# A change to a kernel

A Trainium2 kernel in Tile for eight cores. Each change is traced through the code before it is run; then its result is given, and at the end why.

## The reference

~~~python
import numpy as np
import jax
import jax.numpy as jnp
def _softmax(x, axis=-1):
    return jax.nn.softmax(x, axis=axis)
def _gelu(x):
    return jax.nn.gelu(x, approximate=True)
def _silu(x):
    return jax.nn.silu(x)
def _sigmoid(x):
    return jax.nn.sigmoid(x)
def _layernorm(x, axis=-1, eps=1e-05):
    m = jnp.mean(x, axis=axis, keepdims=True)
    v = jnp.var(x, axis=axis, keepdims=True)
    return (x - m) / jnp.sqrt(v + eps)
def _scatter_add(tgt, idx, src, axis=0):
    return tgt.at[idx].add(src)
def _segment_sum(src, seg, n):
    return jax.ops.segment_sum(src, seg, n)
kernel_name = 'mk_prb_d1_jaxref_r8_384e9b'
def setup_float32(seed: int=0):
    np.random.seed(seed)
    _w = jnp.asarray
    def _L0_attn_setup():
        import math
        import jax, jax.numpy as jnp
        import numpy as np
        B, N, D = (4, 512, 128)
        H, M = (16, 64)
        HD = D // H
        EPS = 1e-06
        def favor_features(data, proj):
            hd = data.shape[-1]
            m = proj.shape[0]
            dn = data / math.sqrt(hd)
            norm_sq = 0.5 * jnp.sum(dn * dn, axis=-1, keepdims=True)
            comb = jnp.einsum('bhnd,md->bhnm', dn, proj) - norm_sq
            comb = comb - jnp.max(comb, axis=-1, keepdims=True)
            return jnp.exp(comb) / math.sqrt(m) + EPS
        key = jax.random.key(0)
        ks = jax.random.split(key, 6)
        x = jax.random.normal(ks[0], (B, N, D), dtype=jnp.float32)
        qkv_w = jax.random.normal(ks[1], (3 * D, D), dtype=jnp.float32) * (1.0 / math.sqrt(D))
        qkv_b = jnp.zeros((3 * D,), dtype=jnp.float32)
        proj_w = jax.random.normal(ks[2], (D, D), dtype=jnp.float32) * (1.0 / math.sqrt(D))
        proj_b = jnp.zeros((D,), dtype=jnp.float32)
        pm = jax.random.normal(ks[3], (M, HD), dtype=jnp.float32)
        pm = pm / jnp.linalg.norm(pm, axis=-1, keepdims=True)
        return {'x': x, 'qkv_w': qkv_w, 'qkv_b': qkv_b, 'proj_w': proj_w, 'proj_b': proj_b, 'projection_matrix': pm}
    _L0_attn_in = _L0_attn_setup()
    def _L0_ffn_setup():
        import jax, jax.numpy as jnp
        import numpy as np
        E = 8
        D = 128
        H = 256
        TOP_K = 2
        key = jax.random.key(0)
        k_x, k_g, k_w1, k_w2 = jax.random.split(key, 4)
        B, S = (4, 256)
        inp = {'input': jax.random.normal(k_x, (B, S, D), dtype=jnp.float32), 'Wg': jax.random.normal(k_g, (D, E), dtype=jnp.float32) * 0.02, 'W1': jax.random.normal(k_w1, (E, D, H), dtype=jnp.float32) * 0.02, 'b1': jnp.zeros((E, H), dtype=jnp.float32), 'W2': jax.random.normal(k_w2, (E, H, D), dtype=jnp.float32) * 0.02, 'b2': jnp.zeros((E, D), dtype=jnp.float32)}
        return inp
    _L0_ffn_in = _L0_ffn_setup()
    _d = {'L0_attn_x': _L0_attn_in['x'], 'L0_attn_qkv_w': _L0_attn_in['qkv_w'], 'L0_attn_qkv_b': _L0_attn_in['qkv_b'], 'L0_attn_proj_w': _L0_attn_in['proj_w'], 'L0_attn_proj_b': _L0_attn_in['proj_b'], 'L0_attn_projection_matrix': _L0_attn_in['projection_matrix'], 'L0_ffn_Wg': _L0_ffn_in['Wg'], 'L0_ffn_W1': _L0_ffn_in['W1'], 'L0_ffn_b1': _L0_ffn_in['b1'], 'L0_ffn_W2': _L0_ffn_in['W2'], 'L0_ffn_b2': _L0_ffn_in['b2']}
    _x0 = _d['L0_attn_x']
    _d['L0_attn_x'] = jax.random.normal(jax.random.fold_in(jax.random.key(0), 1), (8, 1024, 128), dtype=_x0.dtype)
    del _x0
    return _d
def reference_float32(L0_attn_x, L0_attn_qkv_w, L0_attn_qkv_b, L0_attn_proj_w, L0_attn_proj_b, L0_attn_projection_matrix, L0_ffn_Wg, L0_ffn_W1, L0_ffn_b1, L0_ffn_W2, L0_ffn_b2):
    def _L0_attn_ref(x, qkv_w, qkv_b, proj_w, proj_b, projection_matrix):
        import math
        import jax, jax.numpy as jnp
        import numpy as np
        B, N, D = (4, 512, 128)
        H, M = (16, 64)
        HD = D // H
        EPS = 1e-06
        def favor_features(data, proj):
            hd = data.shape[-1]
            m = proj.shape[0]
            dn = data / math.sqrt(hd)
            norm_sq = 0.5 * jnp.sum(dn * dn, axis=-1, keepdims=True)
            comb = jnp.einsum('bhnd,md->bhnm', dn, proj) - norm_sq
            comb = comb - jnp.max(comb, axis=-1, keepdims=True)
            return jnp.exp(comb) / math.sqrt(m) + EPS
        b, n, d = x.shape
        qkv = x @ qkv_w.T + qkv_b
        qkv = qkv.reshape(b, n, 3, H, HD)
        qkv = jnp.transpose(qkv, (2, 0, 3, 1, 4))
        q, k, v = (qkv[0], qkv[1], qkv[2])
        q_p = favor_features(q, projection_matrix)
        k_p = favor_features(k, projection_matrix)
        kv = jnp.einsum('bhnm,bhnv->bhmv', k_p, v)
        out = jnp.einsum('bhnm,bhmv->bhnv', q_p, kv)
        k_sum = jnp.sum(k_p, axis=2)
        normalizer = jnp.einsum('bhnm,bhm->bhn', q_p, k_sum)[..., None]
        out = out / (normalizer + EPS)
        out = jnp.transpose(out, (0, 2, 1, 3)).reshape(b, n, d)
        return out @ proj_w.T + proj_b
    def _L0_ffn_ref(input, Wg, W1, b1, W2, b2):
        import jax, jax.numpy as jnp
        import numpy as np
        E = 8
        D = 128
        H = 256
        TOP_K = 2
        logits = jnp.einsum('bsd,de->bse', input, Wg)
        probs = jax.nn.softmax(logits, axis=-1)
        top_vals, top_idx = jax.lax.top_k(probs, TOP_K)
        top_vals = top_vals / jnp.sum(top_vals, axis=-1, keepdims=True)
        onehot = jax.nn.one_hot(top_idx, E, dtype=input.dtype)
        mask = jnp.sum(onehot, axis=2)
        scores = jnp.sum(onehot * top_vals[..., None], axis=2)
        xm = input[None] * jnp.moveaxis(mask, -1, 0)[..., None]
        h = jnp.einsum('ebsd,edh->ebsh', xm, W1) + b1[:, None, None, :]
        h = jax.nn.relu(h)
        y = jnp.einsum('ebsh,ehd->ebsd', h, W2) + b2[:, None, None, :]
        out = jnp.sum(y * jnp.moveaxis(scores, -1, 0)[..., None], axis=0)
        return out
    x = L0_attn_x
    xn = _layernorm(x, axis=-1)
    x = x + _L0_attn_ref(xn, L0_attn_qkv_w, L0_attn_qkv_b, L0_attn_proj_w, L0_attn_proj_b, L0_attn_projection_matrix) + _L0_ffn_ref(xn, L0_ffn_Wg, L0_ffn_W1, L0_ffn_b1, L0_ffn_W2, L0_ffn_b2)
    return x
_drawn_inputs = setup_float32
def setup_float32(seed=0):
    import zlib
    import numpy as np
    out = dict(_drawn_inputs(seed))
    spreads = {'L0_attn_qkv_b': (0.0, 0.1),
     'L0_attn_proj_b': (0.0, 0.1),
     'L0_ffn_b1': (0.0, 0.538),
     'L0_ffn_b2': (0.0, 0.1)}
    factors = {'L0_attn_projection_matrix': 8.0}
    for name, (base, spread) in spreads.items():
        noise = np.random.default_rng([zlib.crc32(name.encode()), seed]).standard_normal(out[name].shape)
        drawn = base * np.exp(spread * noise) if base else spread * noise
        out[name] = jnp.asarray(drawn.astype(out[name].dtype))
    for name, factor in factors.items():
        out[name] = (out[name] * factor).astype(out[name].dtype)
    return out
def setup_inputs():
    return {k: jnp.asarray(v).astype(jnp.bfloat16) for k, v in setup_float32(0).items()}
def reference(**inputs):
    out = reference_float32(**{k: v.astype(jnp.float32) for k, v in inputs.items()})
    return jax.tree.map(lambda v: v.astype(jnp.bfloat16), out)
~~~

## The kernel

This version passes the check below. Lines that stand in the diff are not repeated here, as marked.

~~~python
import math
import ml_dtypes
import numpy as np
from concourse import bass, mybir
from concourse.libnrt import PhysicalAddress, get_dma_mask_from_physical, logical_to_physical_core_id
BF = mybir.dt.bfloat16
F32 = mybir.dt.float32
ALU = mybir.AluOpType
ACT = mybir.ActivationFunctionType
AX = mybir.AxisListType
PSUM = bass.MemoryType.PSUM
# ... lines 12 to 18 stand in the diff
def _constants():
# ... lines 20 to 48 stand in the diff
        at[k] = (n, n + v.shape[1])
        n += v.shape[1]
        parts.append(v)
    return at, np.concatenate(parts, 1).astype(ml_dtypes.bfloat16)
def kernel(tc, ins, outs):
    nc = tc.nc
    out = outs[0]
# ... lines 56 to 207 stand in the diff
        d8 = wp.tile([128, T, 8], F32, name="d8")
        nc.vector.tensor_tensor(out=d8[:], in0=lg[:], in1=top[:, :, 0:1].broadcast_to([128, T, 8]), op=ALU.subtract)
        e8 = wp.tile([128, T, 8], F32, name="e8")
        nc.scalar.activation(out=e8[:], in_=d8[:], func=ACT.Exp)
        k8 = wp.tile([128, T, 8], F32, name="k8")
        nc.vector.tensor_tensor(out=k8[:], in0=lg[:], in1=top[:, :, 1:2].broadcast_to([128, T, 8]), op=ALU.is_ge)
        nc.vector.tensor_tensor(out=k8[:], in0=k8[:], in1=e8[:], op=ALU.mult)
        z8 = wp.tile([128, T], F32, name="z8")
        nc.vector.tensor_reduce(out=z8[:], in_=k8[:], op=ALU.add, axis=AX.X)
        nc.vector.reciprocal(out=z8[:], in_=z8[:])
        s8 = wp.tile([128, T, 8], BF, name="s8")
        nc.vector.tensor_tensor(out=s8[:], in0=k8[:], in1=z8[:].unsqueeze(2).broadcast_to([128, T, 8]), op=ALU.mult)
        sT_ps = psm.tile([64, 128], BF, name="sT_ps", tag="m")
        nc.tensor.transpose(sT_ps[:], s8[:].rearrange("p t e -> p (t e)"), ident)
# ... lines 222 to 266 stand in the diff
                    stop=True,
# ... lines 268 to 385 stand in the diff
            for arm in tc.SwitchCoreId([mybir.EngineType.Pool, mybir.EngineType.SP]):
                rank = arm.logical % 8
                base = arm.logical - rank
                n4 = arm.node_id_4
                me = arm.pa.phys
                dst = logical_to_physical_core_id(base, n4, trn_type="TRN2")
                pa = PhysicalAddress.from_phys(dst)
                if not rank:
                    cc.wait_entry_barrier(synchronizes=[every[:]])
                for k, (t0, n) in enumerate(CHUNKS):
                    fs = slice(t0 * 128, (t0 + n) * 128)
                    if rank:
                        cc.remote_dma(
                            every[:, rank, fs], y[:].rearrange("p t d -> p (t d)")[:, fs], remote_sem=cc.sems[k],
                            pid=pa.pnc, routing_id=pa.rid, dma_engine_mask=get_dma_mask_from_physical(me, dst),
                        )
                    else:
                        total = 0
                        for r in range(1, 8):
                            ph = logical_to_physical_core_id(base + r, n4, trn_type="TRN2")
                            total += bin(get_dma_mask_from_physical(ph, dst)).count("1")
                        cc.wait_inc(cc.sems[k], total, acquire=[every[:, :, fs]])
                        nc.sync.dma_start(out=ov[:, 0, fs], in_=y[:].rearrange("p t d -> p (t d)")[:, fs])
                        nc.sync.dma_start(out=ov[:, 1:8, fs], in_=every[:, 1:8, fs])
~~~

## The check

Each version is built for the chip and then run in the instruction-level simulator with its race detector on. The run must end, and the outputs must be finite and agree with the reference within bounds. A version can fail by a data race, a semaphore race, a deadlock, NaN or inf, wrong values, a read of memory that it has not written, or a refusal by the build. The simulator fills memory that was never written with NaN and refuses most reads of bytes that still belong to an earlier tile. Tile gives a tile its slot at its first write; tiles of one tag take their slots in the order in which the code first writes them, while other ready work may be reordered; a deadlock over slots is found when the kernel is built.

## Change 1, to the kernel above

~~~diff
--- before.py
+++ after.py
@@ -12,7 +12,8 @@
 T = 8
 EPS = 1e-6
 LN_EPS = 1e-5
-ACT_EXPERTS = (0, 1, 2, 3)
+ACT_EXPERTS = (0, 1, 2, 3, 4, 5)
+DVE_EXPERTS = (6, 7)
 CHUNKS = ((0, 4), (4, 4))
 def input_shard_spec():
     return {"L0_attn_x": (("core_a", "core_b", "hbm"), None, None)}
@@ -20,29 +21,19 @@
     p = np.arange(128)
     cols = {}
     cols["ident"] = np.eye(128)
+    blk = np.zeros((128, 16))
+    blk[p, p // 8] = 1.0
+    cols["pmask"] = blk
     cols["neg"] = -np.eye(128)
-    m = np.eye(128)
-    m[127, :] = -1.0
-    m[:, 127] = 0.0
-    cols["center"] = m
-    blk = np.zeros((128, 8))
-    blk[p, (p // 8) % 8] = 1.0
-    cols["pmask"] = blk
-    ind = np.zeros((128, 4, 128))
-    for q in range(0, 128, 8):
-        jj = (q % 64) // 8
-        ind[q, jj // 2, (jj % 2) * 64 : (jj % 2) * 64 + 64] = -1.0
-    cols["ind"] = ind.reshape(128, 512)
-    pair = np.zeros((128, 16))
-    for hh in range(2):
-        pair[hh * 64 : hh * 64 + 64, hh * 8 : hh * 8 + 8] = 1.0
-    cols["pair"] = pair
+    ind = np.zeros((128, 2, 128))
+    for h in range(16):
+        a = (h % 4) // 2
+        ind[8 * h, a, (h % 2) * 64 : (h % 2) * 64 + 64] = -1.0
+    cols["ind"] = ind.reshape(128, 256)
     tm = np.zeros((128, 8))
     tm[np.arange(64), np.arange(64) // 8] = 1.0
     cols["tmask"] = tm
-    one = np.zeros((128, 128))
-    one[0, 127] = 1.0
-    cols["row127"] = one
+    cols["tie"] = np.tile((np.arange(8) * -1e-6)[None, :], (128, 8))
     at, parts = {}, []
     n = 0
     for k, v in cols.items():
@@ -56,152 +47,140 @@
     x_in = ins["L0_attn_x"]
     at, cval = _constants()
     cdram = nc.inline_tensor(cval, name="consts_bf16")
-    tie = np.tile((np.arange(8) * -1e-6).astype(np.float32)[None, :], (128, 8))
-    tdram = nc.inline_tensor(tie.astype(np.float32), name="consts_tie")
     sdram = nc.dram_tensor("scores_bounce", [64, 128], BF)
+    W1, Wg = ins["L0_ffn_W1"], ins["L0_ffn_Wg"]
     with (
         tc.tile_pool(name="const", bufs=1) as cp,
         tc.tile_pool(name="work", bufs=1) as wp,
         tc.tile_pool(name="fpool", bufs=3) as fp,
         tc.tile_pool(name="small", bufs=4) as sp,
-        tc.tile_pool(name="ps_sc", bufs=2, space=PSUM) as psc,
-        tc.tile_pool(name="ps_h", bufs=2, space=PSUM) as psh,
+        tc.tile_pool(name="ps_big", bufs=1, space=PSUM) as psb,
         tc.tile_pool(name="ps_kv", bufs=1, space=PSUM) as pskv,
         tc.tile_pool(name="ps_m", bufs=1, space=PSUM) as psm,
     ):
         nc.scalar.preload_act_table_set("natural_log_exp_and_others")
         x = wp.tile([128, T, 128], BF, name="x")
         xv = x_in[0, :, :].rearrange("(p t) d -> p t d", t=T)
-        nc.sync.dma_start(out=x[:, 0:4, :], in_=xv[:, 0:4, :])
-        nc.sync.dma_start(out=x[:, 4:8, :], in_=xv[:, 4:8, :])
+        for h in range(2):
+            nc.sync.dma_start(out=x[:, 4 * h : 4 * h + 4, :], in_=xv[:, 4 * h : 4 * h + 4, :])
         C = cp.tile([128, cval.shape[1]], BF, name="C")
         nc.scalar.dma_start(out=C[:], in_=cdram[:, :])
         cc_ = lambda k: C[:, at[k][0] : at[k][1]]
-        wq = cp.tile([128, 3, 128], BF, name="wq")
-        nc.scalar.dma_start(out=wq[:], in_=ins["L0_attn_qkv_w"][:, :].rearrange("(c o) d -> o c d", o=128))
-        bq = cp.tile([128, 3], BF, name="bq")
-        nc.scalar.dma_start(out=bq[:], in_=ins["L0_attn_qkv_b"][:].rearrange("(c o) -> o c", o=128))
         pm = cp.tile([64, 8], BF, name="pm")
         nc.scalar.dma_start(out=pm[:], in_=ins["L0_attn_projection_matrix"][:, :])
-        tiec = cp.tile([128, 64], F32, name="tiec")
-        nc.sync.dma_start(out=tiec[:], in_=tdram[:, :])
+        wq = cp.tile([128, 3, 128], BF, name="wq")
+        nc.sync.dma_start(out=wq[:], in_=ins["L0_attn_qkv_w"][:, :].rearrange("(c o) d -> o c d", o=128))
+        bq = cp.tile([128, 3], BF, name="bq")
+        nc.sync.dma_start(out=bq[:], in_=ins["L0_attn_qkv_b"][:].rearrange("(c o) -> o c", o=128))
+        wgraw = cp.tile([128, 2, 8], BF, name="wgraw")
+        nc.sync.dma_start(out=wgraw[:, 0, :], in_=Wg[:, :])
+        nc.sync.dma_start(out=wgraw[:, 1, :], in_=Wg[127:128, :].broadcast_to([128, 8]))
         w1raw = cp.tile([128, 8, 256], BF, name="w1raw")
-        nc.sync.dma_start(out=w1raw[:], in_=ins["L0_ffn_W1"][:, :, :].rearrange("e d h -> d e h"))
-        wgraw = cp.tile([128, 8], BF, name="wgraw")
-        nc.sync.dma_start(out=wgraw[:], in_=ins["L0_ffn_Wg"][:, :])
-        b1r = cp.tile([1, 2048], BF, name="b1r")
-        nc.sync.dma_start(out=b1r[:], in_=ins["L0_ffn_b1"][:, :].flatten().rearrange("(o n) -> o n", o=1))
+        nc.sync.dma_start(out=w1raw[:], in_=W1[:, :, :].rearrange("e d h -> d e h"))
+        w1last = cp.tile([128, 8, 256], BF, name="w1last")
+        nc.sync.dma_start(
+            out=w1last[:], in_=W1[:, 127:128, :].rearrange("e d h -> d e h").broadcast_to([128, 8, 256])
+        )
+        wp_raw = cp.tile([128, 128], BF, name="wp_raw")
+        nc.sync.dma_start(out=wp_raw[:], in_=ins["L0_attn_proj_w"][:, :])
         w2 = cp.tile([128, 16, 128], BF, name="w2")
-        nc.gpsimd.dma_start(out=w2[:], in_=ins["L0_ffn_W2"][:, :, :].rearrange("e (c h) d -> h (e c) d", h=128))
-        wp_raw = cp.tile([128, 128], BF, name="wp_raw")
-        nc.gpsimd.dma_start(out=wp_raw[:], in_=ins["L0_attn_proj_w"][:, :])
+        nc.sync.dma_start(out=w2[:], in_=ins["L0_ffn_W2"][:, :, :].rearrange("e (c h) d -> h (e c) d", h=128))
         b2rep = cp.tile([64, 128], BF, name="b2rep")
         for t in range(T):
-            nc.gpsimd.dma_start(out=b2rep[t * 8 : t * 8 + 8, :], in_=ins["L0_ffn_b2"][:, :])
+            nc.sync.dma_start(out=b2rep[t * 8 : t * 8 + 8, :], in_=ins["L0_ffn_b2"][:, :])
         b2blk = cp.tile([65, T, 128], BF, name="b2blk")
-        pb = cp.tile([1, 128], BF, name="pb")
-        nc.gpsimd.dma_start(out=pb[:], in_=ins["L0_attn_proj_b"][:].rearrange("(o n) -> o n", o=1))
+        nc.sync.dma_start(
+            out=b2blk[64:65, :, :], in_=ins["L0_attn_proj_b"][:].unsqueeze(0).unsqueeze(0).broadcast_to([1, T, 128])
+        )
         ident = cc_("ident")
-        mhalf = cp.tile([128, T], F32, name="mhalf")
-        nc.gpsimd.memset(mhalf[:], -0.5)
-        kvblk = cp.tile([128, 8, 32], BF, name="kvblk")
-        nc.gpsimd.memset(kvblk[:], 0.0)
-        denblk = cp.tile([128, 8, 32], BF, name="denblk")
-        nc.gpsimd.memset(denblk[:], 0.0)
-        vaug = cp.tile([128, T, 8, 17], BF, name="vaug")
-        nc.gpsimd.memset(vaug[:], 1.0)
+        eps_t = cp.tile([128, 1], F32, name="eps_t")
+        nc.gpsimd.memset(eps_t[:], LN_EPS)
+        xn = wp.tile([128, T, 128], BF, name="xn")
+        nc.gpsimd.memset(xn[:, :, 127:128], 1.0)
         ones = cp.tile([128, 128], BF, name="ones")
         nc.gpsimd.memset(ones[:], 1.0)
+        vaug = cp.tile([128, T, 16, 9], BF, name="vaug")
+        nc.gpsimd.memset(vaug[:, :, :, 8:9], 1.0)
+        sT = cp.tile([65, 128], BF, name="sT")
+        nc.gpsimd.memset(sT[64:65, :], 1.0)
+        kvq = cp.tile([128, 8, 18], BF, name="kvq")
+        nc.gpsimd.memset(kvq[:], 0.0)
         qm = cp.tile([128, T, 16, 8], BF, name="qm")
         nc.gpsimd.memset(qm[:], 0.0)
-        sT = cp.tile([65, 128], BF, name="sT")
-        nc.gpsimd.memset(sT[64:65, :], 1.0)
-        xn = wp.tile([128, T, 128], BF, name="xn")
+        big = psb.tile([128, 6, 512], F32, name="big")
+        pmr = cp.tile([64, 16, 8], BF, name="pmr")
+        nc.vector.tensor_copy(pmr[:], pm[:].unsqueeze(1).broadcast_to([64, 16, 8]))
+        pm_ps = big[:, 5, 0:64]
+        nc.tensor.matmul(pm_ps, lhsT=pmr[:].rearrange("m r d -> m (r d)"), rhs=ident[0:64, 0:64], start=True, stop=True)
+        pmt = cp.tile([128, 64], BF, name="pmt")
+        nc.scalar.copy(pmt[:], pm_ps)
+        pm2 = cp.tile([128, 16, 64], BF, name="pm2")
+        nc.gpsimd.tensor_tensor(
+            out=pm2[:],
+            in0=pmt[:].unsqueeze(1).broadcast_to([128, 16, 64]),
+            in1=cc_("pmask").unsqueeze(2).broadcast_to([128, 16, 64]),
+            op=ALU.mult,
+        )
+        wqs = cp.tile([128, 3, 128], BF, name="wqs")
+        nc.vector.tensor_tensor(
+            out=wqs[:, :, 0:127], in0=wq[:, :, 0:127], in1=wq[:, :, 127:128].broadcast_to([128, 3, 127]), op=ALU.subtract
+        )
+        nc.vector.tensor_copy(wqs[:, :, 127], bq[:])
+        wT_ps = big[:, 4, :].bitcast(BF).rearrange("p (c o) -> p c o", o=128)
+        for c in range(3):
+            nc.tensor.transpose(wT_ps[:, c, :], wqs[:, c, :], ident)
+        wT = cp.tile([128, 4, 128], BF, name="wT")
+        nc.scalar.copy(wT[:, 0:3, :], wT_ps[:, 0:3, :])
         st = wp.tile([128, T, 6], F32, name="st")
         mv = wp.tile([128, T, 2], F32, name="mv")
         rstd = wp.tile([128, T], F32, name="rstd")
         nmr = wp.tile([128, T], F32, name="nmr")
+        xT = wp.tile([128, T, 128], BF, name="xT")
         for h in range(2):
             for t in range(h * 4, h * 4 + 4):
                 nc.vector.bn_stats(out=st[:, t, :], in_=x[:, t, :])
+            for t in range(h * 4, h * 4 + 4):
                 nc.vector.bn_aggr(out=mv[:, t, :], in_=st[:, t, :])
             sl = slice(h * 4, h * 4 + 4)
-            nc.gpsimd.tensor_scalar(out=rstd[:, sl], in0=mv[:, sl, 1], scalar1=LN_EPS, scalar2=None, op0=ALU.add)
-            nc.gpsimd.tensor_tensor(out=rstd[:, sl], in0=rstd[:, sl], in1=mhalf[:, sl], op=ALU.pow)
+            nc.scalar.activation(out=rstd[:, sl], in_=mv[:, sl, 1], func=ACT.Ln, bias=eps_t[:])
+            nc.scalar.activation(out=rstd[:, sl], in_=rstd[:, sl], func=ACT.Exp, scale=-0.5)
             nc.vector.scalar_tensor_tensor(
                 out=nmr[:, sl], in0=mv[:, sl, 0], scalar=-1.0, in1=rstd[:, sl], op0=ALU.mult, op1=ALU.mult
             )
+            xT_ps = big[:, h, :].bitcast(BF)[:, 0:512].rearrange("p (t n) -> p t n", n=128)
             for t in range(h * 4, h * 4 + 4):
-                if t % 2 == 0:
+                if t % 2 == 1:
                     nc.scalar.activation(
-                        out=xn[:, t, :], in_=x[:, t, :], func=ACT.Identity, scale=rstd[:, t : t + 1], bias=nmr[:, t : t + 1]
+                        out=xn[:, t, 0:127], in_=x[:, t, 0:127], func=ACT.Identity, scale=rstd[:, t : t + 1], bias=nmr[:, t : t + 1]
                     )
                 else:
                     nc.vector.tensor_scalar(
-                        out=xn[:, t, :], in0=x[:, t, :], scalar1=rstd[:, t : t + 1], scalar2=nmr[:, t : t + 1],
+                        out=xn[:, t, 0:127], in0=x[:, t, 0:127], scalar1=rstd[:, t : t + 1], scalar2=nmr[:, t : t + 1],
                         op0=ALU.mult, op1=ALU.add,
                     )
-            nc.gpsimd.memset(xn[:, sl, 127:128], 1.0)
-        wqs = cp.tile([128, 3, 128], BF, name="wqs")
-        for c in range(3):
-            nc.vector.tensor_scalar(
-                out=wqs[:, c, :], in0=wq[:, c, :], scalar1=wq[:, c, 127:128], scalar2=None, op0=ALU.subtract
-            )
-            nc.vector.tensor_copy(wqs[:, c, 127:128], bq[:, c : c + 1])
-        wT_ps = psm.tile([128, 4, 128], BF, name="wT_ps", tag="m")
-        for c in range(3):
-            nc.tensor.transpose(wT_ps[:, c, :], wqs[:, c, :], ident)
-        nc.tensor.transpose(wT_ps[:, 3, :], wp_raw[:], ident)
-        wT = cp.tile([128, 4, 128], BF, name="wT")
-        nc.vector.tensor_copy(wT[:], wT_ps[:])
-        pmr = cp.tile([64, 16, 8], BF, name="pmr")
-        nc.vector.tensor_copy(pmr[:], pm[:].unsqueeze(1).broadcast_to([64, 16, 8]))
-        pm_ps = psm.tile([128, 64], F32, name="pm_ps", tag="m")
-        nc.tensor.matmul(pm_ps[:], lhsT=pmr[:].rearrange("m r d -> m (r d)"), rhs=ident[0:64, 0:64], start=True, stop=True)
-        pmt = cp.tile([128, 64], BF, name="pmt")
-        nc.vector.tensor_copy(pmt[:], pm_ps[:])
-        pm2 = cp.tile([128, 8, 64], BF, name="pm2")
-        nc.vector.tensor_tensor(
-            out=pm2[:],
-            in0=pmt[:].unsqueeze(1).broadcast_to([128, 8, 64]),
-            in1=cc_("pmask").unsqueeze(2).broadcast_to([128, 8, 64]),
-            op=ALU.mult,
-        )
-        xT_ps = psc.tile([128, T, 128], BF, name="xT_ps", tag="sc")
-        for t in range(T):
-            nc.tensor.transpose(xT_ps[:, t, :], xn[:, t, :], ident)
-        xT = wp.tile([128, T, 128], BF, name="xT")
-        nc.vector.tensor_copy(xT[:, 0:4, :], xT_ps[:, 0:4, :])
-        nc.scalar.copy(xT[:, 4:8, :], xT_ps[:, 4:8, :])
+                nc.tensor.transpose(xT_ps[:, t % 4, :], xn[:, t, :], ident)
+            if h:
+                nc.scalar.copy(xT[:, sl, :], xT_ps)
+            else:
+                nc.vector.tensor_copy(xT[:, sl, :], xT_ps)
         xTf = xT[:].rearrange("d t n -> d (t n)")
-        kT_ps = psc.tile([128, 1024], F32, name="kT_ps", tag="sc")
+        wg = cp.tile([128, 2, 8], BF, name="wg")
+        wg32 = cp.tile([128, 8], F32, name="wg32")
+        nc.gpsimd.tensor_tensor(out=wg32[:], in0=wgraw[:, 0, :], in1=wgraw[:, 1, :], op=ALU.subtract)
+        nc.gpsimd.tensor_copy(wg[:, 0, :], wg32[:])
+        nc.gpsimd.tensor_tensor(out=wg[:, 1, :], in0=wg32[:], in1=wg[:, 0, :], op=ALU.subtract)
+        lg_ps = psm.tile([128, T, 8], F32, name="lg_ps", tag="m")
+        kT = wp.tile([128, 1024], BF, name="kT")
+        qT = wp.tile([128, 1024], BF, name="qT")
         for h in range(2):
             hs = slice(h * 512, h * 512 + 512)
-            nc.tensor.matmul(kT_ps[:, hs], lhsT=wT[:, 1, :], rhs=xTf[:, hs], start=True, stop=True)
-        kT = wp.tile([128, 1024], BF, name="kT")
-        nc.scalar.copy(kT[:, 0:512], kT_ps[:, 0:512])
-        nc.vector.tensor_copy(kT[:, 512:1024], kT_ps[:, 512:1024])
-        qT_ps = psc.tile([128, 1024], F32, name="qT_ps", tag="sc")
-        for h in range(2):
-            hs = slice(h * 512, h * 512 + 512)
-            nc.tensor.matmul(qT_ps[:, hs], lhsT=wT[:, 0, :], rhs=xTf[:, hs], start=True, stop=True)
-        qT = wp.tile([128, 1024], BF, name="qT")
-        nc.scalar.copy(qT[:], qT_ps[:])
-        v_ps = psc.tile([128, T, 128], F32, name="v_ps", tag="sc")
-        for t in range(T):
-            nc.tensor.matmul(v_ps[:, t, :], lhsT=xT[:, t, :], rhs=wT[:, 2, :], start=True, stop=True)
-        nc.scalar.copy(vaug[:, :, :, 0:16], v_ps[:].rearrange("p t (c u) -> p t c u", u=16))
-        wg_ps = psh.tile([128, 8], F32, name="wg_ps", tag="h")
-        nc.tensor.matmul(wg_ps[:], lhsT=cc_("center"), rhs=wgraw[:], start=True, stop=True)
-        wg = cp.tile([128, 2, 8], BF, name="wg")
-        nc.vector.tensor_copy(wg[:, 0, :], wg_ps[:])
-        nc.vector.tensor_tensor(out=wg[:, 1, :], in0=wg_ps[:], in1=wg[:, 0, :], op=ALU.subtract)
-        lg_ps = psh.tile([128, T, 8], F32, name="lg_ps", tag="h")
-        for t in range(T):
-            nc.tensor.matmul(lg_ps[:, t, :], lhsT=xT[:, t, :], rhs=wg[:, 0, :], start=True, stop=False)
-            nc.tensor.matmul(lg_ps[:, t, :], lhsT=xT[:, t, :], rhs=wg[:, 1, :], start=False, stop=True)
+            nc.tensor.matmul(big[:, 2 + h, :], lhsT=wT[:, 1, :], rhs=xTf[:, hs], start=True, stop=True)
+            for t in range(h * 4, h * 4 + 4):
+                nc.tensor.matmul(lg_ps[:, t, :], lhsT=xT[:, t, :], rhs=wg[:, 0, :], start=True, stop=False)
+                nc.tensor.matmul(lg_ps[:, t, :], lhsT=xT[:, t, :], rhs=wg[:, 1, :], start=False, stop=True)
+            nc.scalar.copy(kT[:, hs], big[:, 2 + h, :])
         lg = wp.tile([128, T, 8], F32, name="lg")
-        nc.vector.tensor_tensor(out=lg[:], in0=lg_ps[:], in1=tiec[:].rearrange("p (t e) -> p t e", e=8), op=ALU.add)
+        nc.vector.tensor_tensor(out=lg[:], in0=lg_ps[:], in1=cc_("tie").rearrange("p (t e) -> p t e", e=8), op=ALU.add)
         top = wp.tile([128, T, 8], F32, name="top")
         for t in range(T):
             nc.vector.max(out=top[:, t, :], in_=lg[:, t, :])
@@ -222,45 +201,41 @@
         nc.vector.tensor_copy(sT[0:64, :], sT_ps[:])
         nc.sync.dma_start(out=sdram[:, :], in_=sT[0:64, :])
         sB = wp.tile([128, T, 8, 128], BF, name="sB")
-        nc.sync.dma_start(
-            out=sB[:].rearrange("p t e n -> p (t e n)"),
-            in_=sdram[:, :].flatten().unsqueeze(0).broadcast_to([128, 8192]),
+        for h in range(4):
+            nc.sync.dma_start(
+                out=sB[:, 2 * h : 2 * h + 2, :, :].rearrange("p t e n -> p (t e n)"),
+                in_=sdram[16 * h : 16 * h + 16, :].flatten().unsqueeze(0).broadcast_to([128, 2048]),
+            )
+        for t in range(T):
+            nc.tensor.matmul(
+                big[:, 4 + t // 4, (t % 4) * 128 : (t % 4) * 128 + 128], lhsT=xT[:, t, :], rhs=wT[:, 2, :], start=True, stop=True
+            )
+        nc.scalar.copy(
+            vaug[:, :, :, 0:8].rearrange("p t h u -> p (t h) u"), big[:, 4:6, :].rearrange("p b (x u) -> p (b x) u", u=8)
         )
         w1 = cp.tile([128, 8, 256], BF, name="w1")
-        w1f = w1[:].rearrange("d e h -> d (e h)")
-        for i in range(4):
-            wps = psh.tile([128, 512], F32, name="wps", tag="h")
-            cs = slice(i * 512, i * 512 + 512)
-            nc.tensor.matmul(
-                wps[:], lhsT=cc_("center"), rhs=w1raw[:].rearrange("d e h -> d (e h)")[:, cs], start=True, stop=False
-            )
-            nc.tensor.matmul(wps[:], lhsT=cc_("row127")[0:1, :], rhs=b1r[:, cs], start=False, stop=True)
-            nc.scalar.copy(w1f[:, cs], wps[:])
+        nc.gpsimd.tensor_tensor(out=w1[:], in0=w1raw[:], in1=w1last[:], op=ALU.subtract)
+        nc.sync.dma_start(out=w1[127:128, :, :], in_=ins["L0_ffn_b1"][:, :].unsqueeze(0))
         nc.gpsimd.tensor_tensor(
             out=b2blk[0:64, :, :],
             in0=b2rep[:].unsqueeze(1).broadcast_to([64, T, 128]),
             in1=cc_("tmask")[0:64, :].unsqueeze(2).broadcast_to([64, T, 128]),
             op=ALU.mult,
         )
-        nc.gpsimd.dma_start(out=b2blk[64:65, :, :], in_=ins["L0_attn_proj_b"][:].unsqueeze(0).unsqueeze(0).broadcast_to([1, T, 128]))
         SC = 1.0 / math.sqrt(8.0)
-        kv_ps = pskv.tile([128, 2, 8, 17], F32, name="kv_ps")
-        for t in range(T):
-            nc.tensor.matmul(
-                kv_ps[:, 1, :, :], lhsT=ones[:], rhs=vaug[:, t, :, :], start=(t == 0), stop=False, skip_group_check=True
-            )
+        kv_ps = pskv.tile([128, 2, 144], F32, name="kv_ps", tag="kv")
         pm2f = pm2[:].rearrange("p j m -> p (j m)")
         for t in range(T):
             ts_ = slice(t * 128, t * 128 + 128)
-            ps = psc.tile([128, 16, 64], F32, name="ps_k", tag="sc")
+            b = 2 * (t % 3)
+            ps = big[:, b : b + 2, :].rearrange("p f (h m) -> p (f h) m", m=64)
             for f in range(2):
-                r = slice(64 * f, 64 * f + 64)
-                nc.tensor.matmul(ps[:, 8 * f : 8 * f + 8, :], lhsT=kT[r, ts_], rhs=pm2f[r, :], start=True, stop=False, skip_group_check=True)
+                nc.tensor.matmul(big[:, b + f, :], lhsT=kT[:, ts_], rhs=pm2f[:, 512 * f : 512 * f + 512], start=True, stop=False, skip_group_check=True)
             km = sp.tile([128, 16], BF, name="km")
-            nc.vector.tensor_reduce(out=km[:], in_=ps[:], op=ALU.max, axis=AX.X)
+            nc.vector.tensor_reduce(out=km[:], in_=ps, op=ALU.max, axis=AX.X)
             for f in range(2):
                 nc.tensor.matmul(
-                    ps[:, 8 * f : 8 * f + 8, :],
+                    big[:, b + f, :],
                     lhsT=cc_("neg"),
                     rhs=km[:, 8 * f : 8 * f + 8].unsqueeze(2).broadcast_to([128, 8, 64]),
                     start=False,
@@ -268,118 +243,179 @@
                     skip_group_check=True,
                 )
             F = fp.tile([128, 8, 128], BF, name="F")
-            nc.scalar.activation(out=F[:].rearrange("p c u -> p (c u)"), in_=ps[:].rearrange("p h m -> p (h m)"), func=ACT.Exp, scale=SC)
+            nc.scalar.activation(out=F[:].rearrange("p c u -> p (c u)"), in_=big[:, b : b + 2, :].rearrange("p f n -> p (f n)"), func=ACT.Exp, scale=SC)
             for c in range(8):
                 nc.tensor.matmul(
-                    kv_ps[:, 0, c, :], lhsT=F[:, c, :], rhs=vaug[:, t, c, :], start=False, stop=(t == T - 1), skip_group_check=True
+                    kv_ps[:, 0, 18 * c : 18 * c + 18], lhsT=F[:, c, :],
+                    rhs=vaug[:, t, 2 * c : 2 * c + 2, :].rearrange("p h u -> p (h u)"),
+                    start=(t == 0 and c == 0), stop=(t == T - 1), skip_group_check=True,
                 )
-        vs = wp.tile([128, 8, 17], F32, name="vs")
-        nc.vector.tensor_scalar(out=vs[:], in0=kv_ps[:, 1, :, :], scalar1=8.0 * EPS, scalar2=None, op0=ALU.mult)
-        kvs = wp.tile([128, 8, 17], F32, name="kvs")
-        nc.vector.tensor_tensor(out=kvs[:], in0=kv_ps[:, 0, :, :], in1=vs[:], op=ALU.add)
-        pair = cc_("pair")
-        for ce in range(2):
-            nc.vector.tensor_tensor(
-                out=kvblk[:, ce::2, ce * 16 : ce * 16 + 16],
-                in0=kvs[:, ce::2, 0:16],
-                in1=pair.unsqueeze(1).broadcast_to([128, 4, 16]),
-                op=ALU.mult,
+            nc.tensor.matmul(
+                kv_ps[:, 1, :], lhsT=ones[:], rhs=vaug[:, t, :, :].rearrange("p h u -> p (h u)"),
+                start=False, stop=(t == T - 1), skip_group_check=True,
             )
-            nc.vector.tensor_tensor(
-                out=denblk[:, ce::2, ce * 16 : ce * 16 + 16],
-                in0=kvs[:, ce::2, 16:17].broadcast_to([128, 4, 16]),
-                in1=pair.unsqueeze(1).broadcast_to([128, 4, 16]),
-                op=ALU.mult,
-            )
-        cs_ps = psm.tile([128, 2], F32, name="cs_ps", tag="m")
-        for c in range(8):
-            j = c // 2
-            jr = slice(32 * j, 32 * j + 32)
-            for n, blk in ((0, kvblk), (1, denblk)):
-                nc.tensor.matmul(cs_ps[jr, n : n + 1], lhsT=blk[:, c, :], rhs=ones[:, 0:1], start=(c % 2 == 0), stop=(c % 2 == 1), skip_group_check=True, tile_position=(0, 32 * j))
-        csb = wp.tile([128, 2], F32, name="csb")
-        nc.vector.tensor_scalar(out=csb[:, 0:1], in0=cs_ps[:, 0:1], scalar1=8.0 * EPS, scalar2=None, op0=ALU.mult)
+            if t == 1:
+                for h in range(2):
+                    hs = slice(h * 512, h * 512 + 512)
+                    nc.tensor.matmul(big[:, 4 + h, :], lhsT=wT[:, 0, :], rhs=xTf[:, hs], start=True, stop=True)
+                    nc.scalar.copy(qT[:, hs], big[:, 4 + h, :])
+                wp_ps = psm.tile([128, 128], BF, name="wp_ps", tag="m")
+                nc.tensor.transpose(wp_ps[:], wp_raw[:], ident)
+                nc.scalar.copy(wT[:, 3, :], wp_ps[:])
+        vs = wp.tile([128, 144], F32, name="vs")
+        nc.vector.tensor_scalar(out=vs[:], in0=kv_ps[:, 1, :], scalar1=8.0 * EPS, scalar2=None, op0=ALU.mult)
+        for hh in range(2):
+            r = slice(64 * hh, 64 * hh + 64)
+            v3 = lambda a: a.rearrange("p (c u) -> p c u", u=18)[r, :, 9 * hh : 9 * hh + 9]
+            nc.vector.tensor_tensor(out=kvq[r, :, 9 * hh : 9 * hh + 9], in0=v3(kv_ps[:, 0, :]), in1=v3(vs[:]), op=ALU.add)
+        c8 = wp.tile([128, 144], BF, name="c8")
         nc.vector.tensor_scalar(
-            out=csb[:, 1:2], in0=cs_ps[:, 1:2], scalar1=8.0 * EPS, scalar2=64.0 * EPS, op0=ALU.mult, op1=ALU.add
-        )
-        qmT = wp.tile([128, T, 128], BF, name="qmT")
-        for g in range(2):
-            for t in range(4 * g, 4 * g + 4):
-                ts_ = slice(t * 128, t * 128 + 128)
-                ps = psc.tile([128, 16, 64], F32, name="ps_q", tag="sc")
-                for f in range(2):
-                    r = slice(64 * f, 64 * f + 64)
-                    nc.tensor.matmul(ps[:, 8 * f : 8 * f + 8, :], lhsT=qT[r, ts_], rhs=pm2f[r, :], start=True, stop=True)
-                nc.vector.tensor_reduce(out=qm[:, t, :, 0], in_=ps[:], op=ALU.max, axis=AX.X)
-            qm_ps = psm.tile([128, 4, 128], BF, name="qm_ps", tag="m")
-            for t in range(4):
-                nc.tensor.transpose(qm_ps[:, t, :], qm[:, 4 * g + t, :, :].rearrange("p h d -> p (h d)"), ident)
-            nc.vector.tensor_copy(qmT[:, 4 * g : 4 * g + 4, :], qm_ps[:])
-        qmTf = qmT[:].rearrange("p t n -> p (t n)")
-        ind = cc_("ind").rearrange("p (c u) -> p c u", c=4)
+            out=c8[:], in0=kvq[:].rearrange("p c u -> p (c u)"), scalar1=8.0 * EPS, scalar2=None, op0=ALU.mult
+        )
         xs = {}
         for e in ACT_EXPERTS:
             xs[e] = wp.tile([128, T, 128], BF, name=f"xs{e}")
-            nc.gpsimd.tensor_tensor(out=xs[e][:], in0=xT[:], in1=sB[:, :, e, :], op=ALU.mult)
-        Eq = wp.tile([128, 4, 2, 1024], BF, name="Eq")
+        for g in range(2):
+            for e in ACT_EXPERTS:
+                s4 = slice(4 * g, 4 * g + 4)
+                nc.gpsimd.tensor_tensor(out=xs[e][:, s4, :], in0=xT[:, s4, :], in1=sB[:, s4, e, :], op=ALU.mult)
+        Eq = wp.tile([128, 8, 1024], BF, name="Eq")
         hT = wp.tile([128, 16, 1024], BF, name="hT")
-        attnT = wp.tile([128, 1024], BF, name="attnT")
+        attnT = wp.tile([128, T, 128], BF, name="attnT")
         y = wp.tile([128, T, 128], BF, name="y")
-        for g in range(2):
+        po = {}
+        def chunk(g, e, c2, bank):
             gs = slice(512 * g, 512 * g + 512)
-            for cq in range(4):
-                ps = psc.tile([128, 2, 512], F32, name="ps_e", tag="sc")
-                for f in range(2):
-                    r = slice(64 * f, 64 * f + 64)
-                    nc.tensor.matmul(ps[:, f, :], lhsT=pm2f[r, cq * 128 : cq * 128 + 128], rhs=qT[r, gs], start=True, stop=False)
-                for f in range(2):
-                    r = slice(64 * f, 64 * f + 64)
-                    nc.tensor.matmul(ps[:, f, :], lhsT=ind[r, cq, :], rhs=qmTf[r, gs], start=False, stop=True)
-                nc.scalar.activation(out=Eq[:, cq, :, gs], in_=ps[:], func=ACT.Exp, scale=SC)
-            nd = psc.tile([128, 2, 512], F32, name="nd", tag="sc")
-            for n, blk in ((1, denblk), (0, kvblk)):
-                for s_ in range(2):
-                    for j in range(4):
-                        c = 2 * j + s_
-                        f, cq = c // 4, c % 4
-                        nc.tensor.matmul(
-                            nd[32 * j : 32 * j + 32, n, :], lhsT=blk[:, c, :], rhs=Eq[:, cq, f, gs], start=(s_ == 0), stop=(s_ == 1),
-                            tile_position=(0, 32 * j), skip_group_check=True,
-                        )
-            ln = sp.tile([128, 512], F32, name="ln", bufs=2)
-            nc.scalar.activation(out=ln[:], in_=nd[:, 1, :], func=ACT.Ln, bias=csb[:, 1:2])
-            rd = sp.tile([128, 512], F32, name="rd", bufs=2)
-            nc.scalar.activation(out=rd[:], in_=ln[:], func=ACT.Exp, scale=-1.0)
-            nc.vector.scalar_tensor_tensor(
-                out=attnT[:, gs], in0=nd[:, 0, :], scalar=csb[:, 0:1], in1=rd[:], op0=ALU.add, op1=ALU.mult
-            )
-            for i in range(16):
-                e, c2 = i // 2, i % 2
-                e = (e // 2) + 4 * (e % 2)
-                ch = 2 * e + c2
-                hp = psh.tile([128, 512], F32, name="hp", tag="h")
-                rhs = xs[e][:].rearrange("d t n -> d (t n)") if e in xs else xTf
-                nc.tensor.matmul(hp[:], lhsT=w1[:, e, c2 * 128 : c2 * 128 + 128], rhs=rhs[:, gs], start=True, stop=True)
-                if e in xs:
-                    nc.scalar.activation(out=hT[:, ch, gs], in_=hp[:], func=ACT.Relu)
-                else:
-                    nc.vector.scalar_tensor_tensor(
-                        out=hT[:, ch, gs].rearrange("h (t n) -> h t n", n=128),
-                        in0=hp[:].rearrange("h (t n) -> h t n", n=128),
-                        scalar=0.0,
-                        in1=sB[:, 4 * g : 4 * g + 4, e, :],
-                        op0=ALU.max,
-                        op1=ALU.mult,
-                    )
-            po = psm.tile([128, 4, 128], F32, name="po", tag="m")
+            ch = 2 * e + c2
+            rhs = xs[e][:].rearrange("d t n -> d (t n)") if e in xs else xTf
+            nc.tensor.matmul(big[:, bank, :], lhsT=w1[:, e, c2 * 128 : c2 * 128 + 128], rhs=rhs[:, gs], start=True, stop=True)
+            if e in xs:
+                nc.scalar.activation(out=hT[:, ch, gs], in_=big[:, bank, :], func=ACT.Relu)
+            else:
+                nc.vector.scalar_tensor_tensor(
+                    out=hT[:, ch, gs].rearrange("h (t n) -> h t n", n=128),
+                    in0=big[:, bank, :].rearrange("h (t n) -> h t n", n=128),
+                    scalar=0.0,
+                    in1=sB[:, 4 * g : 4 * g + 4, e, :],
+                    op0=ALU.max,
+                    op1=ALU.mult,
+                )
+        def down(g, e, c2):
+            ch = 2 * e + c2
             for tl in range(4):
                 t = 4 * g + tl
                 ts_ = slice(t * 128, t * 128 + 128)
-                nc.tensor.matmul(po[:, tl, :], lhsT=sT[:], rhs=b2blk[:, t, :], start=True, stop=False)
-                nc.tensor.matmul(po[:, tl, :], lhsT=attnT[:, ts_], rhs=wT[:, 3, :], start=False, stop=False)
-                for ch in range(16):
-                    nc.tensor.matmul(po[:, tl, :], lhsT=hT[:, ch, ts_], rhs=w2[:, ch, :], start=False, stop=(ch == 15))
-            nc.vector.tensor_tensor(out=y[:, 4 * g : 4 * g + 4, :], in0=po[:], in1=x[:, 4 * g : 4 * g + 4, :], op=ALU.add)
+                nc.tensor.matmul(po[g][:, tl, :], lhsT=hT[:, ch, ts_], rhs=w2[:, ch, :], start=False, stop=False, skip_group_check=True)
+        def start_po(g):
+            for tl in range(4):
+                nc.tensor.matmul(po[g][:, tl, :], lhsT=sT[:], rhs=b2blk[:, 4 * g + tl, :], start=(tl == 0), stop=False, skip_group_check=True)
+        po0 = pskv.tile([128, 4, 128], F32, name="po0", tag="kv")
+        po[0] = po0
+        qmT = wp.tile([128, T, 128], BF, name="qmT")
+        work = [(e, c2) for e in ACT_EXPERTS for c2 in range(2)]
+        pend = []
+        nb = 0
+        for t in range(T):
+            ts_ = slice(t * 128, t * 128 + 128)
+            b = 2 * (t % 2)
+            ps = big[:, b : b + 2, :].rearrange("p f (h m) -> p (f h) m", m=64)
+            for f in range(2):
+                nc.tensor.matmul(big[:, b + f, :], lhsT=qT[:, ts_], rhs=pm2f[:, 512 * f : 512 * f + 512], start=True, stop=True)
+            nc.vector.tensor_reduce(out=qm[:, t, :, 0], in_=ps, op=ALU.max, axis=AX.X)
+            if t % 2 == 1:
+                p2 = slice(t - 1, t + 1)
+                qm_ps = psm.tile([128, 2, 128], BF, name="qm_ps", tag="m")
+                for i in range(2):
+                    nc.tensor.transpose(qm_ps[:, i, :], qm[:, t - 1 + i, :, :].rearrange("p h d -> p (h d)"), ident)
+                nc.vector.tensor_copy(qmT[:, p2, :], qm_ps[:])
+            if t == 0:
+                start_po(0)
+            for _ in range(2 if t % 2 else 1):
+                e, c2 = work.pop(0)
+                chunk(0, e, c2, 4 + nb % 2)
+                nb += 1
+                pend.append((e, c2))
+                if len(pend) > 1:
+                    down(0, *pend.pop(0))
+        down(0, *pend.pop(0))
+        qmTf = qmT[:].rearrange("p t n -> p (t n)")
+        ind = cc_("ind").rearrange("p (a u) -> p a u", a=2)
+        for e in DVE_EXPERTS:
+            for c2 in range(2):
+                chunk(0, e, c2, 4 + nb % 2)
+                nb += 1
+        for p in range(4):
+            pr = slice(256 * p, 256 * p + 256)
+            for a in range(2):
+                hc = slice(256 * a, 256 * a + 256)
+                for q in range(4):
+                    r = slice(32 * q, 32 * q + 32)
+                    c = 2 * q + a
+                    nc.tensor.matmul(
+                        big[:, q, hc], lhsT=pm2f[r, 128 * c : 128 * c + 128], rhs=qT[r, pr], start=True, stop=False,
+                        tile_position=(32 * q, 0), skip_group_check=True,
+                    )
+                for q in range(4):
+                    r = slice(32 * q, 32 * q + 32)
+                    nc.tensor.matmul(
+                        big[:, q, hc], lhsT=ind[r, a, :], rhs=qmTf[r, pr], start=False, stop=True,
+                        tile_position=(32 * q, 0), skip_group_check=True,
+                    )
+                nc.scalar.activation(
+                    out=Eq[:].rearrange("p (q a) n -> p a q n", a=2)[:, a, :, pr], in_=big[:, 0:4, hc], func=ACT.Exp, scale=SC
+                )
+            nd = psm.tile([128, 2, 144], F32, name="nd", tag="m")
+            for i in range(2):
+                t = 2 * p + i
+                ts_ = slice(128 * t, 128 * t + 128)
+                nc.tensor.matmul(nd[:, i, :], lhsT=ones[:], rhs=c8[:], start=(i == 0), stop=False, skip_group_check=True)
+                for c in range(8):
+                    nc.tensor.matmul(
+                        nd[:, i, 18 * c : 18 * c + 18], lhsT=Eq[:, c, ts_], rhs=kvq[:, c, :], start=False, stop=True, skip_group_check=True
+                    )
+            ndv = nd[:].rearrange("p i (h u) -> p i h u", u=9)
+            rd = sp.tile([128, 2, 16], F32, name="rd")
+            nc.vector.tensor_scalar(out=rd[:], in0=ndv[:, :, :, 8], scalar1=64.0 * EPS, scalar2=None, op0=ALU.add)
+            nc.vector.reciprocal(out=rd[:], in_=rd[:])
+            at_ = sp.tile([128, 2, 16, 8], BF, name="at_")
+            nc.vector.tensor_tensor(
+                out=at_[:], in0=ndv[:, :, :, 0:8], in1=rd[:].unsqueeze(3).broadcast_to([128, 2, 16, 8]), op=ALU.mult
+            )
+            aT_ps = psm.tile([128, 2, 128], BF, name="aT_ps", tag="m")
+            for i in range(2):
+                nc.tensor.transpose(aT_ps[:, i, :], at_[:, i, :, :].rearrange("p h u -> p (h u)"), ident)
+            nc.vector.tensor_copy(attnT[:, 2 * p : 2 * p + 2, :], aT_ps[:])
+            if p == 1:
+                for e in DVE_EXPERTS:
+                    for c2 in range(2):
+                        down(0, e, c2)
+                for tl in range(4):
+                    nc.tensor.matmul(po[0][:, tl, :], lhsT=attnT[:, tl, :], rhs=wT[:, 3, :], start=False, stop=True, skip_group_check=True)
+                nc.vector.tensor_tensor(out=y[:, 0:4, :], in0=po[0][:], in1=x[:, 0:4, :], op=ALU.add)
+        po1 = pskv.tile([128, 4, 128], F32, name="po1", tag="kv")
+        po[1] = po1
+        start_po(1)
+        order = []
+        for e in range(6):
+            for c2 in range(2):
+                order.append((e, c2))
+                if len(order) % 4 == 1:
+                    i = len(order) // 4
+                    order.append((DVE_EXPERTS[i // 2 % 2], i % 2)) if i < 4 else None
+        rest = [w for w in [(e, c2) for e in range(8) for c2 in range(2)] if w not in order]
+        order += rest
+        pend = []
+        for e, c2 in order:
+            chunk(1, e, c2, nb % 6)
+            nb += 1
+            pend.append((e, c2))
+            if len(pend) > 2:
+                down(1, *pend.pop(0))
+        for w in pend:
+            down(1, *w)
+        for tl in range(4):
+            nc.tensor.matmul(po[1][:, tl, :], lhsT=attnT[:, 4 + tl, :], rhs=wT[:, 3, :], start=False, stop=True, skip_group_check=True)
+        nc.vector.tensor_tensor(out=y[:, 4:8, :], in0=po[1][:], in1=x[:, 4:8, :], op=ALU.add)
         every = wp.tile([128, 8, T * 128], BF, name="every")
         ov = out[:, :, :].rearrange("r (p t) d -> p r (t d)", t=T)
         with tc.collective(replica_groups=[list(range(8))], shared_outs=[every[:]], sems=len(CHUNKS)) as cc:
~~~

### Trace

1. The hunks in diff order.
 - Constants: experts split 6/2. `pmask` becomes 16 wide, `ind` becomes [128,2,128], `tie` becomes a bf16 column set; `center`, `pair` and `row127` go.
 - Setup: pool `ps_big` holds one tile `big` of 6 banks; `w1last`, the second plane of `wgraw`, `eps_t`, 9-wide `vaug` and `kvq` are new, and most loads move to SP.
 - The layernorm's transposes and the projections move into slices of `big`. The gate logits use tag "m".
 - `sB` arrives in four DMAs; `w1` is built on GpSimd and gets row 127 from `b1`.
 - The K loop rotates three bank pairs; `kv_ps` takes tag "kv".
 - The Q loop is mixed with expert chunks. `Eq` is built by 32-row tiles; `nd`, `aT_ps`, `po0`, `po1` follow.

2. PSUM space. `big` is 6*512*4 = 12288 bytes, six banks. `kv_ps` is 1152 bytes and `po0`/`po1` 2048 bytes, one bank on tag "kv". Tag "m" holds at most 1152 bytes, one bank. The total is eight banks, exactly the memory.

3. Constants. `tie` is tiled to (128,64) and rearranges as 8x8; its bf16 values stay distinct and decreasing. `blk[p, p // 8]` gives 16 heads of 8 rows. `ind[8 * h, a, ...]` with a=(h%4)//2: h=0 gives a=0, columns 0:64; h=7 gives a=1, columns 64:128; h=15 gives row 120, a=1. With q=h//4 and c=2q+a, c equals h//2 each time. `cc_("center")`, `cc_("pair")` and `row127` have no remaining reader in the printed lines.

4. Is the bias fold intact? Normalised x sums to zero over d, so subtracting column 127 and putting the bias there is exact. `xn[:, :, 127:128]` is set to 1.0, and both normalising branches write only 0:127. `wqs` writes 0:127 and then `wqs[:, :, 127]` from `bq`. For Wg, row 127 becomes zero, which is right because there is no gate bias. For W1, the GpSimd subtraction writes all rows and the DMA `w1[127:128, :, :]` follows in code on overlapping bytes, so Tile orders it. `rstd` is exp(-0.5*ln(var+eps)), with `eps_t` written by memset. The fold holds.

5. First uses of `big`. `pm_ps` is bank 5, `wT_ps` bank 4 as 1024 bf16, `xT_ps` banks 0 and 1 with the first 512 bf16 each. Transposes write bf16 from bf16, in aligned runs of 128. K projection writes banks 2 and 3; V writes banks 4 and 5 after the copies that read `wT_ps` and `pm_ps`. The V copy reads all 1024 columns; element (t, h, u) sits at (t%4)*128+8h+u in bank 4+t//4, which the (b x) u view reads in order. `wT_ps[:, 0:3, :]` is all that is copied, and plane 3 of `wT` comes from `wp_ps` at t == 1, before any read of `wT[:, 3, :]`.

6. K loop. t=0 uses banks 0,1; t=1 banks 2,3; then Q projection uses 4,5; t=2 uses 4,5 after the `qT` copies; t=7 uses b=2. One matmul per head group f with K=128 writes 512 columns, and `pm2` masks other heads. The row maximum is then subtracted by the `neg` matmul without start, onto bits that are set. The mixed 2-D output and 3-D moving shapes cover 512 elements each.

7. Do the written-bits in `kv_ps` work? Only t=0, c=0 has start; it clears the bank's bits. c=1..7 and the `ones` matmul into plane 1 then find clear bits and overwrite; t=1..7 accumulate. The `ones` matmul does not need `F`. Could it be taken ahead of the start matmul and have its bits cleared? Both write one bank of one tensor, and Tile keeps queue order for two TensorE instructions there; the Trainium skill's PSUM page says matmul writes land in issue order. The suspicion closes on that order. The page's idiom of a first start only, with disjoint columns, is what this does.

8. Algebra of the attention. `kvq` keeps, for rows 64hh.., columns 18c+9hh.., Ek·v + 8eps·sum(v); the other blocks stay zero from the memset. `c8` is 8eps times that, and `ones`·`c8` sums over the 64 features of each head. Multiplying numerator and denominator by 64 leaves 64·eps in the denominator, which `scalar1=64.0 * EPS` adds. Column 8 of each nine is the k sum because `vaug[..., 8:9]` is one. This matches the reference.

9. `nd`. i=0 starts and clears; its c matmuls accumulate on set bits. i=1 has start=False: bits are clear for columns 144:288, so it overwrites and then adds. `ndv` index 9*(2c+hh)+u equals 18c+9hh+u. No stale data is read.

10. Row tiles. For p, a, q: `lhsT=pm2f[r, 128c..]`, r=32q..32q+32, output bank q. Row tile q writes only bank q, so different row tiles never share a bank, which the PSUM page would punish. Heads 4q+2a and 4q+2a+1 have rows inside r. The a=1 start clears bank q's bits only after a=0's `ind` matmul in the same bank has been issued. The a=0 `Exp` reads banks 0:4 while a=1 wants to write them; both are in `big`, so Tile serializes that pair by bank. Full-array writes to banks 0..3 from t=6,7 were read by `tensor_reduce`, so a wait lies between. `Eq[(q a)]` receives c=2q+a, and p=3 covers tokens 768:1024.

11. Expert loop for g=0. Counts 1,2,1,2,... give 12 pops for 12 entries. `pend` ends with one entry and it is drained. Banks 4/5 alternate. `start_po(0)` runs at t=0 before any `down`; tl=0 clears, tl=1..3 overwrite. The DVE experts' `down` runs at p == 1, after their chunks. `attnT` planes 0..3 are ready at p=1.

12. Expert loop for g=1. `order` grows to 1, adds (6,0); at 5 adds (6,1); at 9 adds (7,0); at 13 adds (7,1); it ends at 16 with `rest` empty. All pairs occur once. `for w in pend` drains the last two.

13. Deadlock over tags? "m": `lg_ps`, `sT_ps`, `wp_ps`, four `qm_ps`, then `nd` and `aT_ps` alternating; each is read by work that needs no later "m" tile. "kv": `kv_ps` is finished by `vs` and `kvq`, `po0` by `y[:, 0:4, :]`, both ahead of the next tile. No cycle forms.

14. Remaining operands. `sB` DMA h reads rows 16h..16h+16, that is 2048 values for t=2h,2h+1. No GpSimd instruction touches PSUM. DVE pairs of SBUF inputs start in the same quadrant. `b2blk` row 64 is written by DMA and rows 0:64 by GpSimd. `every` and the collective are unchanged. `Eq` stays 16 KiB; two more `xs` add 4 KiB and `w1last` adds 4 KiB, with the growth well below the remaining room.

15. Weighing. No step ends in a fault. The riskiest new access is the shared-bank accumulation of `kv_ps[:, 1, :]` with start only in `start=(t == 0 and c == 0)`; queue order in one bank closes it. Second are the row tiles, closed by `big[:, q, hc]`. Some doubt stays over builder checks on bitcast slices. The forecast is a pass.

Verdict before the run: it passes the check (chance of passing: 84 in 100).

### Result

The version passed the check.

## Why change 1 passed

A near version gave wrong values:

~~~text
AssertionError: relative error 1.071931e-01 > 2e-2
assert 0.10719314469305545 < 0.02
~~~

From that version to this one:

~~~diff
--- before.py
+++ after.py
@@ -249,9 +249,9 @@
                     kv_ps[:, 0, 18 * c : 18 * c + 18], lhsT=F[:, c, :],
                     rhs=vaug[:, t, 2 * c : 2 * c + 2, :].rearrange("p h u -> p (h u)"),
-                    start=(t == 0), stop=(t == T - 1), skip_group_check=True,
+                    start=(t == 0 and c == 0), stop=(t == T - 1), skip_group_check=True,
                 )
             nc.tensor.matmul(
                 kv_ps[:, 1, :], lhsT=ones[:], rhs=vaug[:, t, :, :].rearrange("p h u -> p (h u)"),
-                start=(t == 0), stop=(t == T - 1), skip_group_check=True,
+                start=False, stop=(t == T - 1), skip_group_check=True,
             )
             if t == 1:
@@ -309,5 +309,5 @@
         def start_po(g):
             for tl in range(4):
-                nc.tensor.matmul(po[g][:, tl, :], lhsT=sT[:], rhs=b2blk[:, 4 * g + tl, :], start=True, stop=False, skip_group_check=True)
+                nc.tensor.matmul(po[g][:, tl, :], lhsT=sT[:], rhs=b2blk[:, 4 * g + tl, :], start=(tl == 0), stop=False, skip_group_check=True)
         po0 = pskv.tile([128, 4, 128], F32, name="po0", tag="kv")
         po[0] = po0
@@ -369,5 +369,5 @@
                 t = 2 * p + i
                 ts_ = slice(128 * t, 128 * t + 128)
-                nc.tensor.matmul(nd[:, i, :], lhsT=ones[:], rhs=c8[:], start=True, stop=False, skip_group_check=True)
+                nc.tensor.matmul(nd[:, i, :], lhsT=ones[:], rhs=c8[:], start=(i == 0), stop=False, skip_group_check=True)
                 for c in range(8):
                     nc.tensor.matmul(
~~~

The easiest place to break is a PSUM bank holding several sums that stay open together. The PSUM skill page gives the deciding rule: a first matmul clears the written-bits of its whole bank on the quadrants it writes, and a later matmul overwrites where a bit is clear.

In `kv_ps`, eight slices of plane 0 and plane 1 stay open over all eight t. `start=(t == 0 and c == 0)` with `start=False` on the `ones` matmul clears once; the other regions are overwritten first, then accumulate.

The near version had `start=(t == 0)` on all nine matmuls. The plane 1 start came last and cleared plane 0's bits, so t=1 overwrote the t=0 products.

In `start_po`, `start=True` for each tl left bits set only for tl=3. The first `down` then overwrote the `sT`·`b2blk` term, `b2` and projection bias included, for tl=0..2. `start=(tl == 0)` prevents this.

Both losses are finite, which fits "relative error 1.071931e-01 > 2e-2". The message names no tensor, and how much each loss adds was not run. The `nd` start is not a likely part: slice i=0 has received all its matmuls before i=1 starts, and nothing accumulates into it later.

The trace in hindsight. The forecast was right. Step 7 decided it: it found one start for the whole `kv_ps` bank and disjoint columns that overwrite first. Step 11 made the same check for `start_po`, "tl=0 clears, tl=1..3 overwrite", and step 9 for `nd`.

The recounts agree: eight banks, 12 pops for 12 entries, 16 entries in `order`, and 18c+9hh+u for the `nd` column.

Step 7 relied on Tile keeping the `ones` matmul behind the start matmul; the pass supports this for this build. The doubt in step 15 over "builder checks on bitcast slices" is settled for the build. The run on a chip was not run.

To carry over. When a change packs several accumulation groups into one PSUM bank, list every start in issue order and check that none falls between another group's first and last matmul on the same quadrants; a start after a group is complete does not change its data.
